# A change to a kernel

A Trainium2 kernel in Tile for eight cores. Each change is traced through the code before it is run; then its result is given, and at the end why.

## The inputs

From the reference program:

~~~python
kernel_name = 'mk_xattn_ffn_d2_seqx_r4_952b55'
~~~

The reference program's inputs, by name, type and shape, before any split over the cores:

~~~text
x: bfloat16 [8, 256, 256]
ctx_1024: bfloat16 [8, 256, 256]
L0_ffn_w_gate: bfloat16 [768, 256]
L0_ffn_w_up: bfloat16 [768, 256]
L0_ffn_w_down: bfloat16 [256, 768]
L1_xattn_Wq: bfloat16 [256, 256]
L1_xattn_bq: bfloat16 [256]
L1_xattn_Wk: bfloat16 [256, 256]
L1_xattn_bk: bfloat16 [256]
L1_xattn_Wv: bfloat16 [256, 256]
L1_xattn_bv: bfloat16 [256]
L1_xattn_Wo: bfloat16 [256, 256]
L1_xattn_bo: bfloat16 [256]
L1_ffn_W1: bfloat16 [8, 256, 512]
L1_ffn_b1: bfloat16 [8, 512]
L1_ffn_W2: bfloat16 [8, 512, 256]
L1_ffn_b2: bfloat16 [8, 256]
L1_ffn_Wr: bfloat16 [256, 8]
L1_ffn_br: bfloat16 [8]
~~~

## The kernel

This version passes the check below. Parts that the changes do not touch are left out, as marked.

~~~python
from concourse import mybir
import numpy as np
import ml_dtypes
BF = mybir.dt.bfloat16
F = mybir.dt.float32
I16 = mybir.dt.int16
I32 = mybir.dt.int32
U16 = mybir.dt.uint16
ALU = mybir.AluOpType
AX = mybir.AxisListType
ACT = mybir.ActivationFunctionType
CORES = ("core_a", "core_b", "hbm")
QMAX = 32767.0
NEG = -1.0e30
BOUND2 = 57600.0
def input_shard_spec():
    return {
        "x": (CORES, None, None),
        "ctx_1024": (CORES, None, None),
        "L0_ffn_w_gate": (CORES, None),
        "L0_ffn_w_up": (CORES, None),
        "L0_ffn_w_down": (CORES, None),
    }
def _mask():
# ... lines 25 to 29 left out
    return np.tile(m, (4, 8)).astype(ml_dtypes.bfloat16)
def _consts(nc):
    ident = nc.inline_tensor(np.eye(128, dtype=np.float32).astype(ml_dtypes.bfloat16), name="c_ident")
    identf = nc.inline_tensor(np.eye(128, dtype=np.float32), name="c_identf")
    mask = nc.inline_tensor(_mask(), name="c_mask")
    sel = np.zeros((2, 2, 128), np.float32)
    sel[0, 0] = 1
    sel[1, 1] = 1
    sel = nc.inline_tensor(sel, name="c_sel")
    blk = nc.inline_tensor(np.repeat(np.eye(4, dtype=np.float32), 32, axis=0).astype(ml_dtypes.bfloat16), name="c_blk")
    desc = nc.inline_tensor(np.tile(np.arange(8, 0, -1, dtype=np.float32), (128, 2)), name="c_desc")
    return ident, identf, mask, sel, desc, blk
def kernel(tc, ins, outs):
    nc = tc.nc
    out = outs[0]
    mm = nc.tensor.matmul
    V = nc.vector
    A = nc.scalar
    P = nc.gpsimd
    x, ctx = ins["x"], ins["ctx_1024"]
    c_ident, c_identf, c_mask, c_sel, c_desc, c_blk = _consts(nc)
    E = mybir.EngineType
    with (
        tc.manual_schedule(engines={E.PE, E.DVE, E.Activation, E.Pool}),
        tc.sbuf_pool(name="sb", bufs=1) as sp,
        tc.sbuf_pool(name="rot", bufs=3) as rp,
        tc.psum_pool(name="ps2", bufs=2) as pp2,
        tc.psum_pool(name="ps1", bufs=4) as pp1,
    ):
        def sb(shape, dt, name):
            return sp.tile(shape, dt, name=name)
        def ps2(dt=F):
            return pp2.tile([128, 2, 512 if dt is F else 1024], dt, name="w2b", tag="w2b")
        def ps1(dt=F):
            return pp1.tile([128, 512 if dt is F else 1024], dt, name="w1b", tag="w1b")
# ... lines 65 to 70 left out
        identf = sb([128, 128], F, "identf")
        sel = sb([2, 2, 128], F, "sel")
        desc = sb([128, 2, 8], F, "desc")
        blk = sb([128, 4], BF, "blk")
# ... lines 75 to 78 left out
        wr = sb([128, 2, 8], BF, "wr")
        br = sb([1, 8], BF, "br")
        b1 = sb([32, 128], BF, "b1")
        b2 = sb([8, 256], BF, "b2")
        w1 = sb([128, 8, 2, 512], BF, "w1")
        w2 = sb([128, 8, 4, 256], BF, "w2")
        ones = sb([128, 512], BF, "ones")
        mhalf = sb([128, 2, 1], F, "mhalf")
        xn0 = sb([128, 2, 272], BF, "xn0")
        wqT = sb([128, 2, 2, 16, 32], BF, "wqT")
        V1 = sb([128, 2, 16, 17], BF, "V1")
        gst = sb([2, 4], F, "gst")
        P.memset(ct[:, :, 256:272], 0.0)
        P.memset(xn0[:, :, 256:272], 0.0)
        P.memset(mhalf[:], -0.5)
        V.memset(vA[:, :, :, 16:32], 1.0)
# ... lines 95 to 98 left out
        V.memset(gst[:], 0.0)
        def load(eng, dst, src):
            eng.dma_start(out=dst, in_=src)
        S = nc.sync
# ... lines 103 to 109 left out
        for i in range(4):
            base = (i % 2) * 128 + (i // 2) * 64
            load(S, vA[:, :, i, 0:16], ctx[0, base : base + 64, :].rearrange("(g s) (h d) -> (s h) g d", s=8, d=16))
        for n, nm in enumerate(("Wq", "Wk", "Wv", "Wo")):
            load(S, wx[:, n], ins["L1_xattn_" + nm].rearrange("(t p) c -> p t c", p=128))
        def load1(e):
            load(S, w1[:, e : e + 2].rearrange("p e k f -> p (e k) f"), ins["L1_ffn_W1"][e : e + 2].rearrange("e (k p) f -> p (e k) f", p=128))
        def load2(eng, e):
            load(eng, w2[:, e : e + 2].rearrange("p e k f -> p (e k) f"), ins["L1_ffn_W2"][e : e + 2].rearrange("e (k p) f -> p (e k) f", p=128))
        load1(0)
        load(S, identf[:], c_identf[:])
        load(S, sel[:], c_sel[:])
        load(S, blk[:], c_blk[:])
        load1(2)
        for n, nm in enumerate(("bq", "bk")):
            load(S, bst[:, n], ins["L1_xattn_" + nm].rearrange("(o c) -> o c", o=1))
        for n, nm in enumerate(("bv", "bo")):
            load(S, bvo[:, n], ins["L1_xattn_" + nm].rearrange("(o c) -> o c", o=1))
        load1(4)
        load(S, desc[:].rearrange("p a b -> p (a b)"), c_desc[:])
        load(S, wr[:], ins["L1_ffn_Wr"].rearrange("(k p) e -> p k e", p=128))
        load(S, br[:], ins["L1_ffn_br"].rearrange("(o c) -> o c", o=1))
        load1(6)
        load(S, b1[:], ins["L1_ffn_b1"].rearrange("e (k f) -> (e k) f", f=128))
        load(S, b2[:], ins["L1_ffn_b2"][:, :])
        load2(S, 0)
        gu_all = sb([128, 4, 8, 96], BF, "gu_all")
        dn_all = sb([128, 6, 8, 32], BF, "dn_all")
        evs = [sb([2, 8, 1], F, f"ev{r}") for r in range(4)]
        every = [sb([128, 8, 256], BF, f"every{t}") for t in range(2)]
        with tc.collective(
            replica_groups=[list(range(8))],
            shared_outs=[gu_all[:], dn_all[:]] + [e[:] for e in every + evs],
            sems=8,
        ) as cc:
            def bcast(dst, src, sem, pat):
                cc.remote_dma_broadcast_einops(dst, src, remote_sem=cc.sems[sem], repeat=pat)
                cc.wait_inc(cc.sems[sem], 16, acquire=[dst])
            def warm(n):
                w = ps1()
                for _ in range(n):
                    mm(w[:, 0:256], lhsT=ident[:], rhs=ones[:, 0:256], start=True, stop=True)
            def stats(src, tag):
                st = sb([128, 2, 6], F, "st" + tag)
                mv = sb([128, 2, 2], F, "mv" + tag)
                rs = sb([128, 2, 1], F, "rs" + tag)
                for t in range(2):
                    V.bn_stats(st[:, t], src[:, t])
                for t in range(2):
                    V.bn_aggr(mv[:, t], st[:, t])
                V.tensor_scalar(rs[:], mv[:, :, 1:2], 1e-5, None, ALU.add)
                P.tensor_tensor(rs[:], rs[:], mhalf[:], ALU.pow)
                return mv, rs
            def head_transpose_k(src, dst):
                w = ps2()
                wv = w[:].rearrange("p b (h s) -> p (b h) s", s=64)
# ... lines 166 to 175 left out
            def head_transpose_q(src, dst):
                for b in range(2):
                    w = ps1()
                    wv = w[:].rearrange("p (h s) -> p h s", s=32)
                    for h in range(16):
                        for i in range(4):
                            base = 64 * (i // 2) + 32 * b
                            mm(
                                wv[32 * i : 32 * i + 32, h],
                                lhsT=src[:, i % 2, 16 * h : 16 * h + 32],
                                rhs=ident[:, base : base + 32],
                                start=True, stop=True, tile_position=(0, 32 * i),
                            )
                    (A.copy if b else V.tensor_copy)(dst[:, 32 * b : 32 * b + 32].rearrange("p s h -> p h s"), wv)
            def transpose_tok(src, w):
                for k in range(2):
                    for t in range(2):
                        nc.tensor.transpose(w[:, 256 * k + 128 * t : 256 * k + 128 * t + 128], src[:, t, 128 * k : 128 * k + 128], ident[:])
            def transpose_two(src, dst):
                for k in range(2):
                    w = ps1(BF)
# ... lines 197 to 203 left out
            qT = sb([128, 64, 16], BF, "qT")
# ... lines 205 to 212 left out
            wv3 = wraw[:].rearrange("p m (b k) -> p (m b) k", k=32)
            am = sb([96, 24], F, "am")
            V.tensor_reduce(am[:], wv3, AX.X, ALU.max, apply_absolute_value=True)
            ws = sb([96, 24], F, "ws")
            V.tensor_scalar(ws[:], am[:], 1.0 / 7.0, 1e-12, ALU.mult, ALU.max)
            wri = sb([96, 24], F, "wri")
            V.reciprocal(wri[:], ws[:])
            wq = sb([96, 24, 32], F, "wq")
            P.tensor_tensor(wq[:], wv3, wri[:].unsqueeze(2).to_broadcast([96, 24, 32]), ALU.mult)
            P.memset(wqT[:], 0.0)
            head_transpose_q(xn0, qT)
            PT = sb([128, 4, 8, 32], BF, "PT")
            nmx = sb([128, 4, 8], BF, "nmx")
            pe = sb([128, 4, 8, 32], BF, "pe")
# ... lines 227 to 305 left out
            x1 = sb([128, 2, 256], F, "x1")
# ... lines 307 to 323 left out
            wvoT = sb([128, 2, 2, 256], BF, "wvoT")
            b1T = sb([128, 32], F, "b1T")
            KT = sb([128, 4, 256], BF, "KT")
            bcol = sb([128, 2, 4], F, "bcol")
            bvT = sb([128, 2], BF, "bvT")
            bob = sb([128, 256], F, "bob")
            k2m = sb([4, 1], F, "k2m")
            def prep_w(n):
                w = ps1(BF)
                transpose_tok(wx[:, n], w)
                if n < 2:
                    A.copy(wqT[:, n, :, :, 0:16], w[:, 0:512].rearrange("p (k h d) -> p k h d", k=2, d=16))
                else:
                    A.copy(wvoT[:, n - 2], w[:, 0:512].rearrange("p (k c) -> p k c", k=2))
            def prep_bias():
                w = ps1()
                for n in range(2):
                    for hg in range(4):
                        mm(w[:, 4 * n + hg : 4 * n + hg + 1], lhsT=bqk[:, n, 4 * hg : 4 * hg + 4].rearrange("p h d -> p (h d)"), rhs=ones[0:1, 0:1], start=True, stop=True)
                for k in range(2):
                    mm(w[:, 8 + k : 9 + k], lhsT=bvo[0:1, 0, 128 * k : 128 * k + 128], rhs=ones[0:1, 0:1], start=True, stop=True)
                A.copy(bcol[:].rearrange("p n g -> p (n g)"), w[:, 0:8])
                A.copy(bvT[:], w[:, 8:10])
            def proj(dst_ps, n, src, hg):
                o = dst_ps[:, 256 * (hg % 2) : 256 * (hg % 2) + 256]
                for k in range(2):
                    mm(o, lhsT=wqT[:, n, k, 4 * hg : 4 * hg + 4].rearrange("p h d -> p (h d)"), rhs=src[:, k], start=(k == 0), stop=(k == 1))
                return o
            def prep_kv():
                for hp in range(2):
                    w = ps1()
                    o = [proj(w, 1, cT, hg) for hg in (2 * hp, 2 * hp + 1)]
                    for b in range(2):
                        hg = 2 * hp + b
                        A.activation(KT[:, hg], o[b], ACT.Identity, bias=bcol[:, 1, hg : hg + 1])
                w = ps1()
                for t in range(2):
                    for k in range(2):
                        mm(w[:, 256 * t : 256 * t + 256], lhsT=cT[:, k, 128 * t : 128 * t + 128], rhs=wvoT[:, 0, k], start=(k == 0), stop=(k == 1))
                A.copy(V1[:, :, :, 0:16], w[:].rearrange("p (t h d) -> p t h d", t=2, d=16))
            def prep_o():
                w = ps2(BF)
                nc.tensor.transpose(w[:, 0, 0:32], b1[:], ident[0:32, 0:32])
                A.copy(b1T[:], w[:, 0, 0:32])
                w = ps2()[:, 0]
                mm(w[:, 0:256], lhsT=ones[0:1, 0:128], rhs=bvo[:, 1], start=True, stop=False)
                for k in range(2):
                    mm(w[:, 0:256], lhsT=bvT[:, k : k + 1].to_broadcast([128, 128]), rhs=wvoT[:, 1, k], start=False, stop=(k == 1))
                A.copy(bob[:], w[:, 0:256])
            def norm2(src, dst, tag, pool=None):
                sq = sb([128, 4, 256], BF, "sq" + tag)
                V.tensor_tensor(sq[:], src[:], src[:], ALU.mult)
                part = sb([4, 2], F, "sp" + tag)
                for b in range(2):
                    w = ps1() if pool else ps2()[:, 0]
                    mm(w[0:4, 0:512], lhsT=blk[:], rhs=sq[:, 2 * b : 2 * b + 2].rearrange("p g s -> p (g s)"), start=True, stop=True)
                    V.tensor_reduce(part[:, b : b + 1], w[0:4, 0:512], AX.X, ALU.max)
                V.tensor_reduce(dst[:], part[:], AX.X, ALU.max)
            prep_bias()
            prep_w(1)
            prep_w(2)
            prep_w(0)
            prep_kv()
            def send_max(loc, n, r):
                tp = ps2()
                nc.tensor.transpose(tp[0:n, 0, 0:128], loc[:], identf[:])
                V.tensor_reduce(gst[0:n, r : r + 1], tp[0:n, 0, 0:128], AX.X, ALU.max)
                bcast(evs[r][:], gst[:, r : r + 1], 2 + r, "R p f -> S p R f")
            def recv_max(n, r, floor):
                gp = ps2()
                for f in range(n):
                    mm(gp[:, 0, 8 * f : 8 * f + 8], lhsT=sel[:, f], rhs=evs[r][:].rearrange("p r f -> p (r f)"), start=True, stop=True)
                u = sb([128, n], F, f"gu{r}")
                inv = sb([128, n], F, f"gi{r}")
                junk = sb([128, 8 * n], F, f"gj{r}")
                for f in reversed(range(n)):
                    V.tensor_scalar(junk[:, 8 * f : 8 * f + 8], gp[:, 0, 8 * f : 8 * f + 8], 1.0 / QMAX, floor, ALU.mult, ALU.max, accum_out=u[:, f : f + 1])
                V.reciprocal(inv[:], u[:])
                return u, inv
            def floor_over(s, tag):
                f = sb([128, 1], F, "fl" + tag)
                V.reciprocal(f[:], s)
                V.tensor_scalar(f[:], f[:], 1e-12, None, ALU.mult)
                return f[:]
# ... lines 408 to 417 left out
            xn1 = sb([128, 2, 256], F, "xn1")
            for t in range(2):
                V.tensor_scalar(xn1[:, t], yc[:, t], rs1[:, t], None, ALU.mult)
            xp = [ps1(), ps1()]
            for t in range(2):
                for k in range(2):
                    nc.tensor.transpose(xp[k][:, 128 * t : 128 * t + 128], xn1[:, t, 128 * k : 128 * k + 128], identf[:])
            prep_w(3)
            warm(3)
            s1, i1 = recv_max(1, 0, 1e-12)
            xi = sb([128, 2, 256], I16, "xi")
            xq = sb([128, 2, 256], BF, "xq")
            V.tensor_scalar(xi[:, 0], xp[0][:, 0:256], i1[:], None, ALU.mult)
            A.activation(xi[:, 1], xp[1][:, 0:256], ACT.Copy, scale=i1[:])
            for e in (2, 4, 6):
                load2(A, e)
            for k in range(2):
                V.tensor_copy(xq[:, k], xi[:, k])
            fl2 = floor_over(s1[:], "2")
            guv = gu_all[:].rearrange("p (m k) r i -> p m k (r i)", m=2)
            p01 = [[ps1(), ps1()] for _ in range(2)]
            p2 = ps2()
            def piece(m, p):
                return p01[p][m][:] if p < 2 else p2[:, m]
            lp = sb([128, 2, 3], F, "lp")
            for p in range(3):
                for m in range(2):
                    for c in (2 * p, 2 * p + 1):
                        for k in range(2):
                            mm(piece(m, p)[:, 256 * (c % 2) : 256 * (c % 2) + 256], lhsT=guv[:, m, k, 128 * c : 128 * c + 128], rhs=xq[:, k], start=(k == 0), stop=(k == 1))
                    if p < 2:
                        V.tensor_reduce(lp[:, m, p : p + 1], piece(m, p), AX.X, ALU.max, apply_absolute_value=True)
            for m in range(2):
                V.tensor_reduce(lp[:, m, 2:3], piece(m, 2), AX.X, ALU.max, apply_absolute_value=True)
            lg = sb([128, 2], F, "lg")
            V.tensor_reduce(lg[:], lp[:], AX.X, ALU.max)
            send_max(lg, 2, 1)
            prep_o()
            norm2(KT, k2m, "k")
            u2, i2 = recv_max(2, 1, fl2)
            nu = sb([128, 3, 512], I16, "nu")
            ng = sb([128, 3, 512], I16, "ng")
            th = sb([128, 3, 512], F, "th")
            nsg = sb([128, 3, 512], U16, "nsg")
            ff = sb([128, 3, 512], F, "ff")
            l3 = sb([128, 3], F, "l3")
            s2 = sb([128, 2], F, "s2")
            hsg = sb([128, 1], F, "hsg")
            V.tensor_scalar(hsg[:], u2[:, 1:2], s1[:], 0.5, ALU.mult, ALU.mult)
            for p in range(3):
                A.activation(ng[:, p], piece(1, p), ACT.Copy, scale=i2[:, 1:2])
                A.activation(th[:, p], ng[:, p], ACT.Tanh, scale=hsg[:])
                P.tensor_scalar(nsg[:, p], th[:, p], 32768.0, 32768.0, ALU.mult, ALU.add)
            V.tensor_scalar(nu[:, 0], piece(0, 0), i2[:, 0:1], None, ALU.mult)
            V.tensor_scalar(s2[:], u2[:], s1[:], None, ALU.mult)
            r3 = sb([128, 1], F, "r3")
            V.tensor_scalar(r3[:], s2[:, 1:2], 1.0 / 65536.0, None, ALU.mult)
            fl3 = floor_over(r3[:], "3")
            V.tensor_scalar(nu[:, 1], piece(0, 1), i2[:, 0:1], None, ALU.mult)
            for p in range(3):
                V.tensor_tensor(ff[:, p], ng[:, p], nsg[:, p], ALU.mult)
                V.tensor_reduce(l3[:, p : p + 1], ff[:, p], AX.X, ALU.max, apply_absolute_value=True)
            l3m = sb([128, 1], F, "l3m")
            V.tensor_reduce(l3m[:], l3[:], AX.X, ALU.max)
            send_max(l3m, 1, 2)
            V.tensor_scalar(nu[:, 2], piece(0, 2), i2[:, 0:1], None, ALU.mult)
            u3, i3 = recv_max(1, 2, fl3)
            nf = sb([128, 3, 512], I16, "nf")
            l4 = sb([128, 3], F, "l4")
            for p in range(3):
                if p == 1:
                    A.activation(nf[:, p], ff[:, p], ACT.Copy, scale=i3[:])
                else:
                    V.tensor_scalar(nf[:, p], ff[:, p], i3[:], None, ALU.mult)
                V.tensor_tensor(ff[:, p], nf[:, p], nu[:, p], ALU.mult)
                V.tensor_reduce(l4[:, p : p + 1], ff[:, p], AX.X, ALU.max, apply_absolute_value=True)
            l4m = sb([128, 1], F, "l4m")
            V.tensor_reduce(l4m[:], l4[:], AX.X, ALU.max)
            warm(24)
            send_max(l4m, 1, 3)
            r4 = sb([128, 1], F, "r4")
            V.scalar_tensor_tensor(r4[:], u3[:], r3[:], s2[:, 0:1], ALU.mult, ALU.mult)
            fl4 = floor_over(r4[:], "4")
            warm(3)
            u4, i4 = recv_max(1, 3, fl4)
            no = sb([128, 3, 512], I16, "no")
            nob = sb([128, 6, 256], BF, "nob")
            V.tensor_scalar(no[:, 0], ff[:, 0], i4[:], None, ALU.mult)
            A.activation(no[:, 1], ff[:, 1], ACT.Copy, scale=i4[:])
            V.tensor_copy(nob[:, 0:2], no[:, 0].rearrange("p (c s) -> p c s", c=2))
            V.tensor_scalar(no[:, 2], ff[:, 2], i4[:], None, ALU.mult)
            V.tensor_copy(nob[:, 2:4], no[:, 1].rearrange("p (c s) -> p c s", c=2))
            V.tensor_copy(nob[:, 4:6], no[:, 2].rearrange("p (c s) -> p c s", c=2))
            s4 = sb([128, 1], F, "s4")
            V.tensor_scalar(s4[:], u4[:], r4[:], None, ALU.mult)
            dp = ps2()
            for c in range(6):
                kk = (c % 2) * 3 + c // 2
                for t in range(2):
                    mm(dp[:, t, 0:256], lhsT=nob[:, c, 128 * t : 128 * t + 128], rhs=dn_all[:, kk].rearrange("p r o -> p (r o)"), start=(c == 0), stop=(c == 5))
            x2 = sb([128, 2, 256], F, "x2")
            for t in range(2):
                V.scalar_tensor_tensor(x2[:, t], dp[:, t, 0:256], s4[:], x1[:, t], ALU.mult, ALU.add)
            warm(16)
            xn2 = sb([128, 2, 256], BF, "xn2")
            mv2, rs2 = stats(x2[:], "2")
            x2b = sb([128, 2, 256], F, "x2b")
            for t in range(2):
# ... lines 526 to 530 left out
            Qa = sb([128, 4, 256], BF, "Qa")
            for hg in range(4):
# ... lines 533 to 535 left out
                else:
                    V.tensor_scalar(Qa[:, hg], o, bcol[:, 0, hg : hg + 1], None, ALU.add)
            On = sb([128, 2, 256], BF, "On")
            rcd = sb([128, 2, 16], F, "rcd")
            q2m = sb([4, 1], F, "q2m")
            flag = sb([1, 1], I32, "flag")
            nd = [ps1(), ps1()]
            ndv = [n_[:, 0:272].rearrange("p (t h d) -> p t h d", t=2, d=17) for n_ in nd]
            pxs = [sb([128, 2, 2, 256], BF, f"pexp{n}") for n in range(8)]
            def st(n):
                hg, hp = n // 2, n % 2
                s = ps2()
                for kt in range(2):
                    for h4 in (2 * hp, 2 * hp + 1):
                        mm(
                            s[:, h4 % 2, 256 * kt : 256 * kt + 256],
                            lhsT=KT[32 * h4 : 32 * h4 + 32, hg, 128 * kt : 128 * kt + 128],
                            rhs=Qa[32 * h4 : 32 * h4 + 32, hg, :],
                            start=True, stop=True, tile_position=(32 * h4, 0),
                        )
                px = pxs[n]
                A.activation(px[:].rearrange("p b k q -> p b (k q)"), s[:], ACT.Exp, scale=0.25)
            def pv(n):
                px = pxs[n]
                for b in range(2):
                    for qt in range(2):
                        for kt in range(2):
                            mm(
                                ndv[n // 4][:, qt, (2 * n + b) % 8], lhsT=px[:, b, kt, 128 * qt : 128 * qt + 128],
                                rhs=V1[:, kt, 2 * n + b], start=(kt == 0), stop=(kt == 1),
                            )
            def normalize(half):
                hs = slice(8 * half, 8 * half + 8)
                for t in range(2):
                    V.reciprocal(rcd[:, t, hs], ndv[half][:, t, :, 16])
                    V.tensor_tensor(
                        On[:, t, 128 * half : 128 * half + 128].rearrange("p (h d) -> p h d", d=16), ndv[half][:, t, :, 0:16],
                        rcd[:, t, hs].unsqueeze(2).to_broadcast([128, 8, 16]), ALU.mult,
                    )
            def run(lo, hi):
                st(lo)
                for n in range(lo, hi):
                    if n + 1 < hi:
                        st(n + 1)
                    pv(n)
            ngm = sb([128, 4, 2, 4, 32], BF, "ngm")
            def true_max():
                P.memset(ngm[:], 0.0)
                for hg in range(4):
                    for hp in range(2):
                        s = ps2()
                        for h4 in (2 * hp, 2 * hp + 1):
                            for qt in range(2):
                                mm(
                                    s[:, h4 % 2, 256 * qt : 256 * qt + 256],
                                    lhsT=Qa[32 * h4 : 32 * h4 + 16, hg, 128 * qt : 128 * qt + 128],
                                    rhs=KT[32 * h4 : 32 * h4 + 16, hg, :],
                                    start=True, stop=True, tile_position=(32 * h4, 0),
                                )
                        V.tensor_reduce(
                            ngm[:, hg, :, 2 * hp : 2 * hp + 2, 16].rearrange("p q h -> p h q"),
                            s[:].rearrange("p b (q k) -> p b q k", q=2), AX.X, ALU.max, negate=True,
                        )
                    mp = ps1()
                    for qt in range(2):
                        mm(mp[:, 128 * qt : 128 * qt + 128], lhsT=ngm[:, hg, qt].rearrange("p h d -> p (h d)"), rhs=ident[:], start=True, stop=True)
                    V.tensor_tensor(Qa[:, hg], mp[:, 0:256], Qa[:, hg], ALU.add)
            st(0)
            st(1)
            norm2(Qa, q2m, "q", ps1)
            pv(0)
            st(2)
            fp = ps1()
            mm(fp[0:1, 0:1], lhsT=q2m[:], rhs=k2m[:], start=True, stop=True)
            V.tensor_scalar(flag[:], fp[0:1, 0:1], BOUND2, None, ALU.is_gt)
            pv(1)
            st(3)
            pv(2)
            st(4)
            pv(3)
            normalize(0)
            st(5)
            pv(4)
            fv = nc.values_load(flag[0:1, 0:1], engines=[E.PE, E.DVE, E.Activation, E.Pool])
            with tc.If(fv != 0):
                true_max()
                run(0, 4)
                normalize(0)
# ... lines 624 to 630 left out
            pv(7)
            normalize(1)
            OT = sb([128, 2, 256], BF, "OT")
            op = ps2()
            for k in range(2):
                w = ps1(BF)
                for t in range(2):
                    nc.tensor.transpose(w[:, 128 * t : 128 * t + 128], On[:, t, 128 * k : 128 * k + 128], ident[:])
                A.copy(OT[:, k], w[:, 0:256])
            for k in range(2):
                for t in range(2):
                    mm(op[:, t, 0:256], lhsT=OT[:, k, 128 * t : 128 * t + 128], rhs=wvoT[:, 1, k], start=(k == 0), stop=(k == 1))
            x3 = sb([128, 2, 256], F, "x3")
            for t in range(2):
                V.tensor_tensor(x3[:, t], op[:, t, 0:256], x2b[:, t], ALU.add)
            warm(14)
            xn3 = sb([128, 2, 256], BF, "xn3")
            mv3, rs3 = stats(x3[:], "3")
            for t in range(2):
                V.tensor_scalar(xn3[:, t], x3[:, t], mv3[:, t, 0:1], rs3[:, t], ALU.subtract, ALU.mult)
# ... lines 651 to 655 left out
            mine = sb([128, 2, 256], BF, "mine")
            ohb = sb([128, 2, 8], BF, "ohb")
            ohT = sb([8, 256], BF, "ohT")
            def router():
                rlp = ps1()
                rl = rlp[:, 0:16].rearrange("p (t e) -> p t e", t=2)
                for t in range(2):
                    mm(rl[:, t], lhsT=ones[0:1, 0:128], rhs=br[:], start=True, stop=False)
                    for k in range(2):
                        mm(rl[:, t], lhsT=xT3[:, k, 128 * t : 128 * t + 128], rhs=wr[:, k], start=False, stop=(k == 1))
                return rl
# ... lines 667 to 685 left out
            def up(e, nv):
                hz = [ps1(), ps1()]
                for f in range(4):
                    for k in range(2):
                        mm(hz[f // 2][:, 256 * (f % 2) : 256 * (f % 2) + 256], lhsT=w1[:, e, k, 128 * f : 128 * f + 128], rhs=xT3[:, k], start=(k == 0), stop=(k == 1))
                for f in range(4):
                    hv = hz[f // 2][:, 256 * (f % 2) : 256 * (f % 2) + 256]
                    bias = b1T[:, 4 * e + f : 4 * e + f + 1]
                    if f < 2 or not nv:
                        A.activation(hTs[e][:, f], hv, ACT.Relu, bias=bias)
                    else:
                        V.tensor_scalar(hTs[e][:, f], hv, bias, 0.0, ALU.add, ALU.max)
            def down(e, t):
                y = ps2()[:, 0]
                for f in range(4):
                    mm(y[:, 0:256], lhsT=hTs[e][:, f, 128 * t : 128 * t + 128], rhs=w2[:, e, f], start=(f == 0), stop=(f == 3))
                V.scalar_tensor_tensor((mine if e == 7 else acc)[:, t], y[:, 0:256], oh[:, t, e : e + 1], (x3 if e == 0 else acc)[:, t], ALU.mult, ALU.add)
            def emit(t):
                bcast(every[t][:], mine[:, t], 6 + t, "R p f -> S p R f")
                nc.sync.dma_start(out=out[:, 128 * t : 128 * t + 128, :].rearrange("r p c -> p r c"), in_=every[t][:])
            rl = router()
            up(0, 0)
# ... lines 708 to 723 left out
~~~

## The check

Each version is built for the chip and then run in the instruction-level simulator with its race detector on. The run must end, and the outputs must be finite and agree with the reference within bounds. A version can fail by a data race, a semaphore race, a deadlock, NaN or inf, wrong values, a read of memory that it has not written, or a refusal by the build. The simulator fills memory that was never written with NaN and refuses most reads of bytes that still belong to an earlier tile. Tile gives a tile its slot at its first write; tiles of one tag take their slots in the order in which the code first writes them, while other ready work may be reordered; a deadlock over slots is found when the kernel is built. The race detector takes semaphore waits and drains, with what follows from them, as order. Queue order serves between TensorE's matmuls and transposes, except in the row-tile case below; on another engine it does not order a compute instruction's write after an earlier compute instruction's read, whatever the distance. It also counts as data races, when nothing orders them, two engines on one PSUM bank and 32-partition quadrant, reads included; two matmuls from different row tiles of one tiling mode into one bank and quadrant; and two Pool instructions in which different Q7 cores both read or both write the same 16 partitions, the cores being counted from each operand's start partition. A wait on an engine's compute instruction covers its earlier compute instructions. Most reads of SBUF or PSUM bytes last written under another tensor's name are refused, padding included.

## Change 1, to the kernel above

~~~diff
--- before.py
+++ after.py
@@ -12,6 +12,7 @@
 CORES = ("core_a", "core_b", "hbm")
 QMAX = 32767.0
 NEG = -1.0e30
+NEGF = 0.2786
 BOUND2 = 57600.0
 def input_shard_spec():
     return {
@@ -50,7 +51,7 @@
     c_ident, c_identf, c_mask, c_sel, c_desc, c_blk = _consts(nc)
     E = mybir.EngineType
     with (
-        tc.manual_schedule(engines={E.PE, E.DVE, E.Activation, E.Pool}),
+        tc.manual_schedule(engines={E.PE, E.DVE, E.Activation, E.Pool, E.SP}),
         tc.sbuf_pool(name="sb", bufs=1) as sp,
         tc.sbuf_pool(name="rot", bufs=3) as rp,
         tc.psum_pool(name="ps2", bufs=2) as pp2,
@@ -87,7 +88,7 @@
         xn0 = sb([128, 2, 272], BF, "xn0")
         wqT = sb([128, 2, 2, 16, 32], BF, "wqT")
         V1 = sb([128, 2, 16, 17], BF, "V1")
-        gst = sb([2, 4], F, "gst")
+        gst = sb([2, 6], F, "gst")
         P.memset(ct[:, :, 256:272], 0.0)
         P.memset(xn0[:, :, 256:272], 0.0)
         P.memset(mhalf[:], -0.5)
@@ -112,35 +113,41 @@
             load(S, vA[:, :, i, 0:16], ctx[0, base : base + 64, :].rearrange("(g s) (h d) -> (s h) g d", s=8, d=16))
         for n, nm in enumerate(("Wq", "Wk", "Wv", "Wo")):
             load(S, wx[:, n], ins["L1_xattn_" + nm].rearrange("(t p) c -> p t c", p=128))
-        def load1(e):
-            load(S, w1[:, e : e + 2].rearrange("p e k f -> p (e k) f"), ins["L1_ffn_W1"][e : e + 2].rearrange("e (k p) f -> p (e k) f", p=128))
-        def load2(eng, e):
-            load(eng, w2[:, e : e + 2].rearrange("p e k f -> p (e k) f"), ins["L1_ffn_W2"][e : e + 2].rearrange("e (k p) f -> p (e k) f", p=128))
-        load1(0)
+        def load1(e, k):
+            load(S, w1[:, e, k], ins["L1_ffn_W1"][e, 128 * k : 128 * k + 128, :])
+        def load2(e, k):
+            load(S, w2[:, e, 2 * k : 2 * k + 2], ins["L1_ffn_W2"][e, 256 * k : 256 * k + 256, :].rearrange("(k p) f -> p k f", p=128))
         load(S, identf[:], c_identf[:])
         load(S, sel[:], c_sel[:])
         load(S, blk[:], c_blk[:])
-        load1(2)
         for n, nm in enumerate(("bq", "bk")):
             load(S, bst[:, n], ins["L1_xattn_" + nm].rearrange("(o c) -> o c", o=1))
         for n, nm in enumerate(("bv", "bo")):
             load(S, bvo[:, n], ins["L1_xattn_" + nm].rearrange("(o c) -> o c", o=1))
-        load1(4)
-        load(S, desc[:].rearrange("p a b -> p (a b)"), c_desc[:])
-        load(S, wr[:], ins["L1_ffn_Wr"].rearrange("(k p) e -> p k e", p=128))
-        load(S, br[:], ins["L1_ffn_br"].rearrange("(o c) -> o c", o=1))
-        load1(6)
-        load(S, b1[:], ins["L1_ffn_b1"].rearrange("e (k f) -> (e k) f", f=128))
-        load(S, b2[:], ins["L1_ffn_b2"][:, :])
-        load2(S, 0)
+        for e in range(5):
+            for k in range(2):
+                load1(e, k)
+        def load_rest():
+            load(S, b1[:], ins["L1_ffn_b1"].rearrange("e (k f) -> (e k) f", f=128))
+            load(S, b2[:], ins["L1_ffn_b2"][:, :])
+            load(S, desc[:].rearrange("p a b -> p (a b)"), c_desc[:])
+            load(S, wr[:], ins["L1_ffn_Wr"].rearrange("(k p) e -> p k e", p=128))
+            load(S, br[:], ins["L1_ffn_br"].rearrange("(o c) -> o c", o=1))
+            for e in range(5, 8):
+                for k in range(2):
+                    load1(e, k)
+        def load_w2(lo, hi):
+            for e in range(lo, hi):
+                for k in range(2):
+                    load2(e, k)
         gu_all = sb([128, 4, 8, 96], BF, "gu_all")
         dn_all = sb([128, 6, 8, 32], BF, "dn_all")
-        evs = [sb([2, 8, 1], F, f"ev{r}") for r in range(4)]
+        evs = [sb([2, 8, 1], F, f"ev{r}") for r in range(6)]
         every = [sb([128, 8, 256], BF, f"every{t}") for t in range(2)]
         with tc.collective(
             replica_groups=[list(range(8))],
             shared_outs=[gu_all[:], dn_all[:]] + [e[:] for e in every + evs],
-            sems=8,
+            sems=10,
         ) as cc:
             def bcast(dst, src, sem, pat):
                 cc.remote_dma_broadcast_einops(dst, src, remote_sem=cc.sems[sem], repeat=pat)
@@ -186,7 +193,7 @@
                                 rhs=ident[:, base : base + 32],
                                 start=True, stop=True, tile_position=(0, 32 * i),
                             )
-                    (A.copy if b else V.tensor_copy)(dst[:, 32 * b : 32 * b + 32].rearrange("p s h -> p h s"), wv)
+                    (V.tensor_copy if b else A.copy)(dst[:, 32 * b : 32 * b + 32].rearrange("p s h -> p h s"), wv)
             def transpose_tok(src, w):
                 for k in range(2):
                     for t in range(2):
@@ -213,6 +220,7 @@
             wv3 = wraw[:].rearrange("p m (b k) -> p (m b) k", k=32)
             am = sb([96, 24], F, "am")
             V.tensor_reduce(am[:], wv3, AX.X, ALU.max, apply_absolute_value=True)
+            head_transpose_q(xn0, qT)
             ws = sb([96, 24], F, "ws")
             V.tensor_scalar(ws[:], am[:], 1.0 / 7.0, 1e-12, ALU.mult, ALU.max)
             wri = sb([96, 24], F, "wri")
@@ -220,7 +228,7 @@
             wq = sb([96, 24, 32], F, "wq")
             P.tensor_tensor(wq[:], wv3, wri[:].unsqueeze(2).to_broadcast([96, 24, 32]), ALU.mult)
             P.memset(wqT[:], 0.0)
-            head_transpose_q(xn0, qT)
+            fence = sb([128, 4], BF, "fence")
             PT = sb([128, 4, 8, 32], BF, "PT")
             nmx = sb([128, 4, 8], BF, "nmx")
             pe = sb([128, 4, 8, 32], BF, "pe")
@@ -327,7 +335,7 @@
             bcol = sb([128, 2, 4], F, "bcol")
             bvT = sb([128, 2], BF, "bvT")
             bob = sb([128, 256], F, "bob")
-            k2m = sb([4, 1], F, "k2m")
+            k2m = sb([1, 1], F, "k2m")
             def prep_w(n):
                 w = ps1(BF)
                 transpose_tok(wx[:, n], w)
@@ -356,6 +364,7 @@
                     for b in range(2):
                         hg = 2 * hp + b
                         A.activation(KT[:, hg], o[b], ACT.Identity, bias=bcol[:, 1, hg : hg + 1])
+            def prep_v():
                 w = ps1()
                 for t in range(2):
                     for k in range(2):
@@ -370,36 +379,42 @@
                 for k in range(2):
                     mm(w[:, 0:256], lhsT=bvT[:, k : k + 1].to_broadcast([128, 128]), rhs=wvoT[:, 1, k], start=False, stop=(k == 1))
                 A.copy(bob[:], w[:, 0:256])
-            def norm2(src, dst, tag, pool=None):
-                sq = sb([128, 4, 256], BF, "sq" + tag)
-                V.tensor_tensor(sq[:], src[:], src[:], ALU.mult)
-                part = sb([4, 2], F, "sp" + tag)
-                for b in range(2):
-                    w = ps1() if pool else ps2()[:, 0]
-                    mm(w[0:4, 0:512], lhsT=blk[:], rhs=sq[:, 2 * b : 2 * b + 2].rearrange("p g s -> p (g s)"), start=True, stop=True)
-                    V.tensor_reduce(part[:, b : b + 1], w[0:4, 0:512], AX.X, ALU.max)
-                V.tensor_reduce(dst[:], part[:], AX.X, ALU.max)
+            sqs = sb([128, 4, 256], BF, "sqs")
+            ncol = sb([128, 2], F, "ncol")
+            def square(src):
+                V.tensor_tensor(sqs[:], src[:], src[:], ALU.mult)
+            def norm_mm(n):
+                w = ps1()
+                for hg in range(4):
+                    for t in range(2):
+                        mm(w[:, 8 * hg + 4 * t : 8 * hg + 4 * t + 4], lhsT=sqs[:, hg, 128 * t : 128 * t + 128], rhs=blk[:], start=True, stop=True)
+                V.tensor_reduce(ncol[:, n : n + 1], w[:, 0:32], AX.X, ALU.max)
+            def norm_max(n, dst):
+                w = ps1()
+                nc.tensor.transpose(w[0:1, 0:128], ncol[:, n : n + 1], identf[:])
+                V.tensor_reduce(dst[:], w[0:1, 0:128], AX.X, ALU.max)
             prep_bias()
             prep_w(1)
+            prep_w(0)
             prep_w(2)
-            prep_w(0)
             prep_kv()
-            def send_max(loc, n, r):
-                tp = ps2()
-                nc.tensor.transpose(tp[0:n, 0, 0:128], loc[:], identf[:])
-                V.tensor_reduce(gst[0:n, r : r + 1], tp[0:n, 0, 0:128], AX.X, ALU.max)
+            def send_max(loc, n, r, pool=None):
+                tp = (pool or ps2)()
+                tv = tp[:, 0] if pool is None else tp[:]
+                nc.tensor.transpose(tv[0:n, 0:128], loc[:], identf[:])
+                V.tensor_reduce(gst[0:n, r : r + 1], tv[0:n, 0:128], AX.X, ALU.max)
                 bcast(evs[r][:], gst[:, r : r + 1], 2 + r, "R p f -> S p R f")
-            def recv_max(n, r, floor):
+            def spread(n, r):
                 gp = ps2()
                 for f in range(n):
                     mm(gp[:, 0, 8 * f : 8 * f + 8], lhsT=sel[:, f], rhs=evs[r][:].rearrange("p r f -> p (r f)"), start=True, stop=True)
-                u = sb([128, n], F, f"gu{r}")
-                inv = sb([128, n], F, f"gi{r}")
-                junk = sb([128, 8 * n], F, f"gj{r}")
-                for f in reversed(range(n)):
-                    V.tensor_scalar(junk[:, 8 * f : 8 * f + 8], gp[:, 0, 8 * f : 8 * f + 8], 1.0 / QMAX, floor, ALU.mult, ALU.max, accum_out=u[:, f : f + 1])
-                V.reciprocal(inv[:], u[:])
-                return u, inv
+                return gp[:, 0]
+            def unit(gp, n, floor, u, inv):
+                V.tensor_scalar(junk[:, 0:n], gp[:, 0:n], 1.0 / QMAX, floor, ALU.mult, ALU.max, accum_out=u)
+                V.reciprocal(inv, u)
+            junk = sb([128, 16], F, "junk")
+            def scal(name):
+                return sb([128, 1], F, name)[:]
             def floor_over(s, tag):
                 f = sb([128, 1], F, "fl" + tag)
                 V.reciprocal(f[:], s)
@@ -418,98 +433,138 @@
             xn1 = sb([128, 2, 256], F, "xn1")
             for t in range(2):
                 V.tensor_scalar(xn1[:, t], yc[:, t], rs1[:, t], None, ALU.mult)
+            prep_v()
             xp = [ps1(), ps1()]
             for t in range(2):
                 for k in range(2):
                     nc.tensor.transpose(xp[k][:, 128 * t : 128 * t + 128], xn1[:, t, 128 * k : 128 * k + 128], identf[:])
+            square(KT)
             prep_w(3)
-            warm(3)
-            s1, i1 = recv_max(1, 0, 1e-12)
+            warm(2)
+            s1, i1 = scal("s1"), scal("i1")
+            unit(spread(1, 0), 8, 1e-12, s1, i1)
+            warm(8)
             xi = sb([128, 2, 256], I16, "xi")
             xq = sb([128, 2, 256], BF, "xq")
-            V.tensor_scalar(xi[:, 0], xp[0][:, 0:256], i1[:], None, ALU.mult)
-            A.activation(xi[:, 1], xp[1][:, 0:256], ACT.Copy, scale=i1[:])
-            for e in (2, 4, 6):
-                load2(A, e)
+            V.tensor_scalar(xi[:, 0], xp[0][:, 0:256], i1, None, ALU.mult)
+            A.activation(xi[:, 1], xp[1][:, 0:256], ACT.Copy, scale=i1)
             for k in range(2):
                 V.tensor_copy(xq[:, k], xi[:, k])
-            fl2 = floor_over(s1[:], "2")
+            S.dma_start(out=fence[0:1, 0:4], in_=xq[0:1, 0, 0:4])
+            load_rest()
+            fl2 = floor_over(s1, "2")
             guv = gu_all[:].rearrange("p (m k) r i -> p m k (r i)", m=2)
             p01 = [[ps1(), ps1()] for _ in range(2)]
             p2 = ps2()
             def piece(m, p):
                 return p01[p][m][:] if p < 2 else p2[:, m]
-            lp = sb([128, 2, 3], F, "lp")
-            for p in range(3):
-                for m in range(2):
+            for m in (1, 0):
+                for p in range(3):
                     for c in (2 * p, 2 * p + 1):
                         for k in range(2):
                             mm(piece(m, p)[:, 256 * (c % 2) : 256 * (c % 2) + 256], lhsT=guv[:, m, k, 128 * c : 128 * c + 128], rhs=xq[:, k], start=(k == 0), stop=(k == 1))
-                    if p < 2:
-                        V.tensor_reduce(lp[:, m, p : p + 1], piece(m, p), AX.X, ALU.max, apply_absolute_value=True)
-            for m in range(2):
-                V.tensor_reduce(lp[:, m, 2:3], piece(m, 2), AX.X, ALU.max, apply_absolute_value=True)
+            lgp = sb([128, 2, 3], F, "lgp")
             lg = sb([128, 2], F, "lg")
-            V.tensor_reduce(lg[:], lp[:], AX.X, ALU.max)
+            for p in range(3):
+                V.tensor_reduce(lgp[:, 0, p : p + 1], piece(1, p), AX.X, ALU.min, negate=True)
+                V.tensor_reduce(lgp[:, 1, p : p + 1], piece(1, p), AX.X, ALU.max)
+            V.tensor_reduce(lg[:], lgp[:], AX.X, ALU.max)
             send_max(lg, 2, 1)
-            prep_o()
-            norm2(KT, k2m, "k")
-            u2, i2 = recv_max(2, 1, fl2)
+            lup = sb([128, 3], F, "lup")
+            lu = sb([128, 1], F, "lu")
+            for p in range(3):
+                V.tensor_reduce(lup[:, p : p + 1], piece(0, p), AX.X, ALU.max, apply_absolute_value=True)
+            V.tensor_reduce(lu[:], lup[:], AX.X, ALU.max)
+            send_max(lu, 1, 2)
             nu = sb([128, 3, 512], I16, "nu")
             ng = sb([128, 3, 512], I16, "ng")
             th = sb([128, 3, 512], F, "th")
             nsg = sb([128, 3, 512], U16, "nsg")
+            nf = sb([128, 3, 512], I16, "nf")
             ff = sb([128, 3, 512], F, "ff")
-            l3 = sb([128, 3], F, "l3")
-            s2 = sb([128, 2], F, "s2")
-            hsg = sb([128, 1], F, "hsg")
-            V.tensor_scalar(hsg[:], u2[:, 1:2], s1[:], 0.5, ALU.mult, ALU.mult)
+            gp = spread(2, 1)
+            ug, ig, hsg, gpos = scal("ug"), scal("ig"), scal("hsg"), scal("gpos")
+            unit(gp, 16, fl2, ug, ig)
+            V.tensor_scalar(hsg, ug, s1, 0.5, ALU.mult, ALU.mult)
+            A.activation(ng[:, 0], piece(1, 0), ACT.Copy, scale=ig)
+            V.tensor_scalar(junk[:, 0:8], gp[:, 8:16], 1.0, -3.0e38, ALU.mult, ALU.max, accum_out=gpos)
+            nmax = sb([128, 1], I16, "nmax")
+            V.tensor_scalar(nmax[:], gpos, ig, None, ALU.mult)
+            thm = scal("thm")
+            A.activation(thm, nmax[:], ACT.Tanh, scale=hsg)
             for p in range(3):
-                A.activation(ng[:, p], piece(1, p), ACT.Copy, scale=i2[:, 1:2])
-                A.activation(th[:, p], ng[:, p], ACT.Tanh, scale=hsg[:])
-                P.tensor_scalar(nsg[:, p], th[:, p], 32768.0, 32768.0, ALU.mult, ALU.add)
-            V.tensor_scalar(nu[:, 0], piece(0, 0), i2[:, 0:1], None, ALU.mult)
-            V.tensor_scalar(s2[:], u2[:], s1[:], None, ALU.mult)
-            r3 = sb([128, 1], F, "r3")
-            V.tensor_scalar(r3[:], s2[:, 1:2], 1.0 / 65536.0, None, ALU.mult)
-            fl3 = floor_over(r3[:], "3")
-            V.tensor_scalar(nu[:, 1], piece(0, 1), i2[:, 0:1], None, ALU.mult)
-            for p in range(3):
-                V.tensor_tensor(ff[:, p], ng[:, p], nsg[:, p], ALU.mult)
-                V.tensor_reduce(l3[:, p : p + 1], ff[:, p], AX.X, ALU.max, apply_absolute_value=True)
-            l3m = sb([128, 1], F, "l3m")
-            V.tensor_reduce(l3m[:], l3[:], AX.X, ALU.max)
-            send_max(l3m, 1, 2)
-            V.tensor_scalar(nu[:, 2], piece(0, 2), i2[:, 0:1], None, ALU.mult)
-            u3, i3 = recv_max(1, 2, fl3)
-            nf = sb([128, 3, 512], I16, "nf")
+                A.activation(th[:, p], ng[:, p], ACT.Tanh, scale=hsg)
+                (P if p else V).tensor_scalar(nsg[:, p], th[:, p], 32768.0, 32768.0, ALU.mult, ALU.add)
+                if p == 0:
+                    nsgm = sb([128, 1], U16, "nsgm")
+                    fm, r3, fl3, u3, i3 = (scal(n_) for n_ in ("fm", "r3", "fl3", "u3", "i3"))
+                    V.tensor_scalar(nsgm[:], thm, 32768.0, 32768.0, ALU.mult, ALU.add)
+                    V.tensor_scalar(r3, ug, s1, 1.0 / 65536.0, ALU.mult, ALU.mult)
+                    V.tensor_tensor(fm, nmax[:], nsgm[:], ALU.mult)
+                    V.reciprocal(fl3, r3)
+                    V.tensor_scalar(fl3, fl3, 1e-12, None, ALU.mult)
+                    V.tensor_scalar(u3, fm, 1.0 / QMAX, fl3, ALU.mult, ALU.max)
+                    V.reciprocal(i3, u3)
+                if p < 2:
+                    A.activation(ng[:, p + 1], piece(1, p + 1), ACT.Copy, scale=ig)
+            uu, iu = scal("uu"), scal("iu")
+            unit(spread(1, 2), 8, fl2, uu, iu)
             l4 = sb([128, 3], F, "l4")
-            for p in range(3):
-                if p == 1:
-                    A.activation(nf[:, p], ff[:, p], ACT.Copy, scale=i3[:])
-                else:
-                    V.tensor_scalar(nf[:, p], ff[:, p], i3[:], None, ALU.mult)
+            l4m = sb([128, 1], F, "l4m")
+            def product(p):
+                V.scalar_tensor_tensor(nf[:, p], ng[:, p], i3, nsg[:, p], ALU.mult, ALU.mult)
                 V.tensor_tensor(ff[:, p], nf[:, p], nu[:, p], ALU.mult)
                 V.tensor_reduce(l4[:, p : p + 1], ff[:, p], AX.X, ALU.max, apply_absolute_value=True)
-            l4m = sb([128, 1], F, "l4m")
+            V.tensor_scalar(nu[:, 0], piece(0, 0), iu, None, ALU.mult)
+            for p in (1, 2):
+                A.activation(nu[:, p], piece(0, p), ACT.Copy, scale=iu)
+            S.dma_start(out=fence[0:1, 0:2], in_=nu[0:1, 0, 0:2].bitcast(BF))
+            load_w2(0, 4)
+            flag3 = sb([1, 1], I32, "flag3")
+            V.tensor_scalar(flag3[:], fm[0:1], r3[0:1], NEGF, ALU.mult, ALU.is_lt)
+            for p in range(3):
+                product(p)
             V.tensor_reduce(l4m[:], l4[:], AX.X, ALU.max)
             warm(24)
             send_max(l4m, 1, 3)
-            r4 = sb([128, 1], F, "r4")
-            V.scalar_tensor_tensor(r4[:], u3[:], r3[:], s2[:, 0:1], ALU.mult, ALU.mult)
-            fl4 = floor_over(r4[:], "4")
-            warm(3)
-            u4, i4 = recv_max(1, 3, fl4)
+            prep_o()
+            norm_mm(0)
+            norm_max(0, k2m)
+            r4, fl4 = scal("r4"), None
+            def units4():
+                V.tensor_scalar(r4, u3, r3, s1, ALU.mult, ALU.mult)
+                V.tensor_scalar(r4, r4, uu, None, ALU.mult)
+            units4()
+            fv3 = nc.values_load(flag3[0:1, 0:1], engines=[E.PE, E.DVE, E.Activation, E.Pool])
+            with tc.If(fv3 != 0) as small:
+                l3 = sb([128, 1], F, "l3")
+                V.tensor_tensor(ff[:], ng[:], nsg[:], ALU.mult)
+                V.tensor_reduce(l3[:], ff[:].rearrange("p a b -> p (a b)"), AX.X, ALU.max, apply_absolute_value=True)
+                send_max(l3, 1, 4)
+                unit(spread(1, 4), 8, fl3, u3, i3)
+                for p in range(3):
+                    product(p)
+                V.tensor_reduce(l4m[:], l4[:], AX.X, ALU.max)
+                units4()
+                send_max(l4m, 1, 5)
+                V.tensor_copy(evs[3][:], evs[5][:])
+            with small.Else():
+                for r in (4, 5):
+                    cc.remote_dma_broadcast_einops(evs[r][:], gst[:, r : r + 1], remote_sem=cc.sems[2 + r], repeat="R p f -> S p R f")
+            fl4 = floor_over(r4, "4")
+            u4, i4, s4 = scal("u4"), scal("i4"), scal("s4")
+            unit(spread(1, 3), 8, fl4, u4, i4)
             no = sb([128, 3, 512], I16, "no")
             nob = sb([128, 6, 256], BF, "nob")
-            V.tensor_scalar(no[:, 0], ff[:, 0], i4[:], None, ALU.mult)
-            A.activation(no[:, 1], ff[:, 1], ACT.Copy, scale=i4[:])
+            V.tensor_scalar(no[:, 0], ff[:, 0], i4, None, ALU.mult)
+            A.activation(no[:, 1], ff[:, 1], ACT.Copy, scale=i4)
             V.tensor_copy(nob[:, 0:2], no[:, 0].rearrange("p (c s) -> p c s", c=2))
-            V.tensor_scalar(no[:, 2], ff[:, 2], i4[:], None, ALU.mult)
+            V.tensor_scalar(no[:, 2], ff[:, 2], i4, None, ALU.mult)
             V.tensor_copy(nob[:, 2:4], no[:, 1].rearrange("p (c s) -> p c s", c=2))
             V.tensor_copy(nob[:, 4:6], no[:, 2].rearrange("p (c s) -> p c s", c=2))
-            s4 = sb([128, 1], F, "s4")
-            V.tensor_scalar(s4[:], u4[:], r4[:], None, ALU.mult)
+            S.dma_start(out=fence[0:1, 0:4], in_=nob[0:1, 5, 0:4])
+            load_w2(4, 8)
+            V.tensor_scalar(s4, u4, r4, None, ALU.mult)
             dp = ps2()
             for c in range(6):
                 kk = (c % 2) * 3 + c // 2
@@ -517,7 +572,7 @@
                     mm(dp[:, t, 0:256], lhsT=nob[:, c, 128 * t : 128 * t + 128], rhs=dn_all[:, kk].rearrange("p r o -> p (r o)"), start=(c == 0), stop=(c == 5))
             x2 = sb([128, 2, 256], F, "x2")
             for t in range(2):
-                V.scalar_tensor_tensor(x2[:, t], dp[:, t, 0:256], s4[:], x1[:, t], ALU.mult, ALU.add)
+                V.scalar_tensor_tensor(x2[:, t], dp[:, t, 0:256], s4, x1[:, t], ALU.mult, ALU.add)
             warm(16)
             xn2 = sb([128, 2, 256], BF, "xn2")
             mv2, rs2 = stats(x2[:], "2")
@@ -537,7 +592,7 @@
                     V.tensor_scalar(Qa[:, hg], o, bcol[:, 0, hg : hg + 1], None, ALU.add)
             On = sb([128, 2, 256], BF, "On")
             rcd = sb([128, 2, 16], F, "rcd")
-            q2m = sb([4, 1], F, "q2m")
+            q2m = sb([1, 1], F, "q2m")
             flag = sb([1, 1], I32, "flag")
             nd = [ps1(), ps1()]
             ndv = [n_[:, 0:272].rearrange("p (t h d) -> p t h d", t=2, d=17) for n_ in nd]
@@ -602,12 +657,12 @@
                     V.tensor_tensor(Qa[:, hg], mp[:, 0:256], Qa[:, hg], ALU.add)
             st(0)
             st(1)
-            norm2(Qa, q2m, "q", ps1)
+            square(Qa)
+            norm_mm(1)
             pv(0)
             st(2)
-            fp = ps1()
-            mm(fp[0:1, 0:1], lhsT=q2m[:], rhs=k2m[:], start=True, stop=True)
-            V.tensor_scalar(flag[:], fp[0:1, 0:1], BOUND2, None, ALU.is_gt)
+            norm_max(1, q2m)
+            V.tensor_scalar(flag[:], q2m[:], k2m[:], BOUND2, ALU.mult, ALU.is_gt)
             pv(1)
             st(3)
             pv(2)
@@ -631,18 +686,17 @@
             pv(7)
             normalize(1)
             OT = sb([128, 2, 256], BF, "OT")
-            op = ps2()
             for k in range(2):
                 w = ps1(BF)
                 for t in range(2):
                     nc.tensor.transpose(w[:, 128 * t : 128 * t + 128], On[:, t, 128 * k : 128 * k + 128], ident[:])
                 A.copy(OT[:, k], w[:, 0:256])
-            for k in range(2):
-                for t in range(2):
-                    mm(op[:, t, 0:256], lhsT=OT[:, k, 128 * t : 128 * t + 128], rhs=wvoT[:, 1, k], start=(k == 0), stop=(k == 1))
             x3 = sb([128, 2, 256], F, "x3")
             for t in range(2):
-                V.tensor_tensor(x3[:, t], op[:, t, 0:256], x2b[:, t], ALU.add)
+                op = ps1()
+                for k in range(2):
+                    mm(op[:, 0:256], lhsT=OT[:, k, 128 * t : 128 * t + 128], rhs=wvoT[:, 1, k], start=(k == 0), stop=(k == 1))
+                V.tensor_tensor(x3[:, t], op[:, 0:256], x2b[:, t], ALU.add)
             warm(14)
             xn3 = sb([128, 2, 256], BF, "xn3")
             mv3, rs3 = stats(x3[:], "3")
@@ -696,12 +750,12 @@
                     else:
                         V.tensor_scalar(hTs[e][:, f], hv, bias, 0.0, ALU.add, ALU.max)
             def down(e, t):
-                y = ps2()[:, 0]
+                y = ps1()[:] if t else ps2()[:, 0]
                 for f in range(4):
                     mm(y[:, 0:256], lhsT=hTs[e][:, f, 128 * t : 128 * t + 128], rhs=w2[:, e, f], start=(f == 0), stop=(f == 3))
                 V.scalar_tensor_tensor((mine if e == 7 else acc)[:, t], y[:, 0:256], oh[:, t, e : e + 1], (x3 if e == 0 else acc)[:, t], ALU.mult, ALU.add)
             def emit(t):
-                bcast(every[t][:], mine[:, t], 6 + t, "R p f -> S p R f")
+                bcast(every[t][:], mine[:, t], 8 + t, "R p f -> S p R f")
                 nc.sync.dma_start(out=out[:, 128 * t : 128 * t + 128, :].rearrange("r p c -> p r c"), in_=every[t][:])
             rl = router()
             up(0, 0)
~~~

### Trace

1. The hunks, in order.
- `NEGF` is a new constant, and E.SP joins the manual schedule.
- `gst` grows to [2,6].
- Weight loads are split and partly deferred behind `fence` DMAs. `evs` goes to 6 and sems to 10.
- `head_transpose_q` moves up and swaps its copy engines.
- `k2m` and `q2m` become [1,1]. `prep_v` is split off, and `norm2` becomes `square`, `norm_mm` and `norm_max`.
- `recv_max` becomes `spread` plus `unit` with a shared `junk`.
- The FFN sends the gate minimum and maximum, then the up maximum, and derives the product scale locally. An If/Else on `flag3` holds a slow path.
- `op` and half of `down` move to tag w1b. `emit` uses sems 8 and 9.

2. SP order. SP now follows the code's order, so could a load stand behind a fence that needs that load? The first fence reads `xq`. `load_rest` after it brings b1, b2, desc, wr, br and experts 5 to 7. b1 is first used in `prep_o`, which comes later, and br and wr in `router`. The second fence reads `nu`, the third `nob`, and w2 is used only in `down`. No fence input needs a load after it. Sources, all written earlier: `xq[0:1,0,0:4]`, `nu[0:1,0,0:2].bitcast(BF)` (two 2-byte elements) and `nob[0:1,5,0:4]`.

3. Load shapes. `load1(e,k)` copies rows 128k to 128k+127 into `w1[:,e,k]`, over e = 0..4 and then 5..7. `load2(e,k)` copies 256 rows as "(k p) f -> p k f" into chunks 2k and 2k+1 of four. Calls (0,4) and (4,8) cover all eight experts. No byte of either tensor is left unwritten.

4. Semaphores. `bcast` in `send_max` uses 2+r: r = 0..5 gives 2..7. `emit` takes 8 and 9, and 10 are declared. No two broadcasts share an index on one path. The `gst` memset covers both rows of all six columns, so `gst[:, r:r+1]` is never unwritten, and row 1 is zero for one-value sends.

5. Moved head transposes. `xn0` is read sooner; does the move pass its writer? The crossed lines write `ws`, `wri`, `wq` and `wqT` only. The four outputs of one tile use column positions (0,32i) with one row tile, so no row-tile clash arises. Swapping the copies puts b=0 on ScalarE and b=1 on VectorE, on two separate w1b tiles.

6. w1b slots (4). `prep_v` takes one and its copy frees it. `xp` holds two; `prep_w(3)`, `warm(2)` and `warm(8)` pass through the remainder. `p01` then needs four, and `xp` is freed by the two `xi` lines, which depend only on `spread(1,0)` in w2b. With m = 1 first, the first writes are p01[0][1], p01[1][1], p2, p01[0][0], p01[1][0]. The next w1b user is `warm(24)`, after the `spread(1,2)` that `nu` needs. No cycle.

7. w2b slots (2). `p2` stays held until `nu[:,2]`. The second slot passes through tp(lg), tp(lu), gp and `spread(1,2)`. gp is freed after the `gpos` line, which stands before `unit(spread(1,2)...)` on VectorE and needs nothing of it. Would strict rotation block tp(lu) on `p2`? The passing code wrote several w2b tiles (`prep_o`, `norm2`, `recv_max`) while `p2` was live until nu[:,2], so a freed slot is reused while the older stays held.

8. PSUM banks. VectorE reduces `p2[:,1]` while TensorE may write `p2[:,0]`; one half is [512] fp32, 2 KiB, so these are different banks. ScalarE reads piece(1,p) only after `ig`, which follows both gate reductions. `nu[:,0]` on VectorE and `nu[:,1:3]` on ScalarE read different banks. Tile's same-bank dependencies order the rest.

9. Gate scale. `lgp[:,0]` holds −min and `lgp[:,1]` holds max. `lg` transposes to rows 0 and 1; `spread(2,1)` lays them in columns 0:8 and 8:16. `unit(gp,16,...)` maximises over both, giving the absolute maximum; `gpos` uses 8:16 only. `junk` [128,16] fits both.

10. Local product maximum. Does `fm` equal the removed global maximum? For positive gates `ng*nsg` rises with the gate, and `nmax`, `thm` and `nsgm` repeat the elementwise chain on the global maximum. Negative products have magnitude up to about 0.2785, under NEGF = 0.2786. When `fm*r3` is below that, the If branch takes the real maximum. `product` multiplies (ng·i3)·nsg instead of (ng·nsg)·i3, a last-bit change before rounding. `r4 = u3·r3·s1·uu` equals the removed expression, and `units4` is repeated after the slow path changes `u3`.

11. The If. Can cores branch differently? `fm` and `r3` come from broadcast maxima alone, so all eight agree. In the slow path evs[4] and evs[5] are each sent and awaited. `V.tensor_copy(evs[3][:], evs[5][:])` overwrites evs[3], whose remote writes were awaited in `send_max(l4m,1,3)` before the branch.

12. The Else sends columns 4 and 5 with no `wait_inc`. Who could meet those increments? Semaphores 6 and 7 have waits only in the other arm, and nothing later reads evs[4] or evs[5] or writes gst. So no printed access collides. `values_load` lists four engines without SP, and whether a broadcast places an instruction on SP is not printed; the Trainium skill does not say.

13. Norm bound. `norm_mm` gives [128 tokens, 4] per (hg,t): columns 8hg+4t to +3, 32 in all, each a single matmul. The transpose of `ncol[:,n:n+1]` gives [1,128], reduced to [1,1]. `q2m*k2m > BOUND2` still bounds every head, and both operands sit on partition 0. `sqs` is reused for Qa after `norm_mm(0)` read it; Tile tracks that write after read.

14. Attention tail. `nd` holds two w1b slots, and `norm_mm(1)` and `norm_max(1)` fit beside them. The new `op` tiles come after `normalize(1)`, so nd is free. `down(e,1)` takes one w1b beside `hz` pairs that their own Relu lines free. The order in lines 708 to 723 is left out.

15. Operand rules. GpSimd keeps only SBUF inputs. Pointer scalars paired in one instruction (`r3`, `s1`) are both fp32. `fm[0:1]` and `r3[0:1]` start at partition 0.

16. Weighing: no certain fault follows from printed lines. The riskiest new access is the unawaited pair of broadcasts in the Else. It is closed by the absence of any later reader of evs[4:6] and by `bcast(..., 8 + t, ...)`, which keeps later waits off semaphores 6 and 7. The remaining doubt is the builder's handling of collectives in a branch. The forecast is that the version passes.

Verdict before the run: it passes the check (chance of passing: 71 in 100).

### Result

The version failed with a semaphore race.

~~~text
concourse.bass_interp.WorkerRaceCondition: Worker process crashed during simulation: 1 (exit code 1), 2 (exit code 1), 3 (exit code 1), 4 (exit code 1), 5 (exit code 1), 6 (exit code 1), 8 (exit code 1)
Worker 1 raised bass_rust.SemaphoreRace: Pool (I-3220) clears semaphore 107:collective_6_88 from 32 to 0 but is not ordered after these increments of it, which may then land after it:
core 0 (I-1139) (incremented it to 2)
core 1 (I-1139) (incremented it to 20)
core 2 (I-1139) (incremented it to 22)
core 3 (I-1139) (incremented it to 24)
core 5 (I-1139) (incremented it to 26)
core 4 (I-1139) (incremented it to 28)
core 7 (I-1139) (incremented it to 30)
core 6 (I-1139) (incremented it to 32)
(The other workers' errors are in this exception's `raised`, and on stderr.)
~~~

## Trying a fix

Pool clears semaphore 107, `collective_6_88`, likely `cc.sems[6]`, at 32 where one push round gives 16. The If arm announces 16 on it through `send_max(l3, 1, 4)`; the `small.Else()` arm announces nothing, so the join pads that arm by 16. Yet the change's Else loop also sends. Core 0's I-1139 gives 2, the pad makes 18, and the other seven cores' I-1139 give 20 to 32. The pad alone satisfies the wait at the kernel's end, so none of the eight sends is ordered before the clear. Step 12 looked only for waits and readers. A repair can announce what the Else receives. `bcast` does that for r = 4 and for r = 5, the same slip on `cc.sems[7]`, and keeps both arms' traffic equal.

~~~diff
--- before.py
+++ after.py
@@ -551,5 +551,5 @@
             with small.Else():
                 for r in (4, 5):
-                    cc.remote_dma_broadcast_einops(evs[r][:], gst[:, r : r + 1], remote_sem=cc.sems[2 + r], repeat="R p f -> S p R f")
+                    bcast(evs[r][:], gst[:, r : r + 1], 2 + r, "R p f -> S p R f")
             fl4 = floor_over(r4, "4")
             u4, i4, s4 = scal("u4"), scal("i4"), scal("s4")
~~~

Both arms now announce 16 on slots 6 and 7, so the join has nothing to pad. The wait at the kernel's end needs the eight real increments on each, and the clears come after them. All cores take the same arm, so the count always arrives, and the declaration holds no engine. No tile or semaphore is added. What remains is a fault that the first error hid, such as wrong values or another race. Chance of passing: 84 in 100.

The patched version passed the check.

The run confirms the balance: with the Else arm announcing its sends, the check passes. It does not show `cc.sems[7]` apart from `cc.sems[6]`, since one line serves both, nor the If arm, as the message's count fits the Else; the version was not run on a chip. The patch cures the fault and gives up nothing of the change. Dropping the Else's two sends would be another place to mend, but was not run.

## Why change 1 failed

The tools' rule decides the case. `wait_inc`, as called here, announces a count and holds no engine itself, the join pads the arm with the smaller announced total up to the larger, and on a collective's semaphore the kernel's end waits for the announced count alone. A send that its arm does not announce therefore comes on top of the padding, and the end wait can be met without it.

Before the change every printed broadcast went through `bcast`, which pairs the send with `cc.wait_inc`, and none of the printed ones stood in an arm.

The late counts feed no printed read, as nothing reads `evs[4]` or `evs[5]` on the Else path, and the logged clear found every increment already in.

On a chip an increment may land after the clear, as the message says; not run.

The trace in hindsight. Step 12 stood at the faulty lines and closed them wrongly. It asked who could meet the increments, answered "Semaphores 6 and 7 have waits only in the other arm", and stopped at buffers with no reader. It assumed that an increment without a waiter is harmless, and asked neither what the join does with unequal arms nor what the clear at the kernel's end needs. The printed contrast was there: `bcast` pairs each send with `cc.wait_inc`, the Else does not.

Step 16 repeated that closure. Its `8 + t` argument only keeps `emit` off slots 6 and 7.

Step 4 counted indices but not announced totals per arm.

Step 11 said that evs[3]'s writes were awaited in `send_max(l4m,1,3)` before the branch. `wait_inc` executes nothing there; the later write by `V.tensor_copy(evs[3][:], evs[5][:])` is what waits.

The doubt of step 12 about SP did not come true: the patched version keeps its sends in both arms, leaves SP out of `values_load`, and passed. The doubt of step 16 about the handling of collectives in a branch pointed at the right place, since the padding at the join is part of that handling, but the step did not follow it up.

To carry over. When collective sends are put in the arms of an If, add up for each semaphore and each arm what is sent and what `wait_inc` announces, with the join's padding included. A send whose buffer nobody reads must still be announced or waited for, because its increments have to be ordered before the clear.
